# A change to a kernel

A Trainium2 kernel in raw Bass for eight cores. Each change is traced through the code before it is run; then its result is given, and at the end why.

## The inputs

From the reference program:

~~~python
kernel_name = 'mk_dlrm_tower_d1_rec_r8_51d1a9'
~~~

The reference program's inputs, by name, type and shape, before any split over the cores:

~~~text
dense_ctx: float32 [512, 16]
ids: int32 [512, 8]
tbl_0: float32 [1250, 1024]
tbl_1: float32 [1250, 1024]
tbl_2: float32 [1250, 1024]
tbl_3: float32 [1250, 1024]
tbl_4: float32 [12500, 1024]
tbl_5: float32 [1250, 1024]
tbl_6: float32 [1250, 1024]
tbl_7: float32 [1250, 1024]
W_top1: float32 [1040, 512]
b_top1: float32 [512]
W_top2: float32 [512, 256]
b_top2: float32 [256]
W_top3: float32 [256, 1]
L0_rec_Wn1: float32 [1024, 1024]
L0_rec_bn1: float32 [1024]
L0_rec_Wn2: float32 [1024, 1024]
L0_rec_bn2: float32 [1024]
L0_rec_Wa1: float32 [2048, 1024]
L0_rec_ba1: float32 [1024]
L0_rec_Wa2: float32 [1024, 1024]
L0_rec_ba2: float32 [1024]
L0_rec_Wo1: float32 [2048, 1024]
L0_rec_bo1: float32 [1024]
L0_rec_Wo2: float32 [1024, 1024]
L0_rec_bo2: float32 [1024]
L0_rec_not_idx: int32 [2]
L0_rec_and_pairs: int32 [2, 2]
L0_rec_or_pairs: int32 [1, 2]
~~~

## The kernel

This version passes the check below.

~~~python
from contextlib import ExitStack
import concourse.bass as bass
from concourse import mybir
ALU = mybir.AluOpType
ACT = mybir.ActivationFunctionType
AX = mybir.AxisListType
F32 = mybir.dt.float32
F32R = mybir.dt.float32r
I32 = mybir.dt.int32
CORES = 8
P = 128
R = 512 // CORES
H = 1024
KT = H // P
KH = KT // 2
NF = 8
NPAIR = 6
NG = NF // 2
NE = NF + 2
D1, D2, DC = 512, 256, 16
BANK = 512
SQ = 32
HALVES = ((0, KH), (KH, KH))
QUARTERS = ((0, KH), (KT, KH), (KH, KH), (KT + KH, KH))
def by_rows(layer, parts):
    return [(layer, k, n, c, BANK) for k, n in parts for c in (0, BANK)]
UNITS = (by_rows("n1", HALVES) + by_rows("n2", HALVES) + by_rows("a1", QUARTERS) + by_rows("o1", QUARTERS[:3])
         + [("o1", 12, 2, 0, BANK), ("o1", 12, 2, BANK, BANK), ("o1", 14, 2, 0, BANK), ("o1", 14, 2, BANK, BANK),
            ("a2", 0, 2, 0, BANK), ("a2", 2, 2, 0, BANK), ("a2", 4, 2, 0, BANK), ("a2", 6, 2, 0, BANK),
            ("o2", 0, 2, 0, BANK), ("o2", 2, 2, 0, BANK), ("o2", 4, 2, 0, BANK), ("o2", 6, 2, 0, BANK),
            ("a2", 0, 2, BANK, BANK), ("t1", 0, 2, 0, D1), ("a2", 2, 2, BANK, BANK), ("t1", 2, 2, 0, D1),
            ("a2", 4, 2, BANK, BANK), ("a2", 6, 2, BANK, BANK), ("o2", 0, 4, BANK, BANK // 2), ("o2", 4, 4, BANK, BANK // 2),
            ("o2", 0, 4, BANK + BANK // 2, BANK // 2), ("o2", 4, 2, BANK + BANK // 2, BANK // 2), ("o2", 6, 2, BANK + BANK // 2, BANK // 2), ("t1", 4, 2, 0, D1),
            ("t1", 6, 1, 0, D1), ("t1", 7, 1, 0, D1), ("t2", 0, 2, 0, D2), ("t2", 2, 2, 0, D2)])
N_UNIT = len(UNITS)
FIRST = {name: [v[0] for v in UNITS].index(name) for name in ("n1", "n2", "a1", "o1", "a2", "o2", "t1", "t2")}
U_N1, U_N2, U_A1, U_O1, U_A2, U_O2, U_T1, U_T2 = FIRST.values()
SPLIT = [u for u in range(N_UNIT) if UNITS[u][0] not in ("t1", "t2")]
Z_PARTS = ((0, 4), (4, 2), (6, 2))
UNIT = KHUNIT = KH * BANK
RAW_COLUMNS = 9 * UNIT
HI_COLUMNS = 4 * UNIT
IN_FLIGHT = 16
TOP_AT = 20
def unit(layer, row, column):
    return [v[0:2] + v[3:4] for v in UNITS].index((layer, row, column))
U_Z = (unit("o2", 6, 0), unit("o2", 4, BANK), unit("o2", 6, BANK + BANK // 2))
def split_no(u):
    return SPLIT.index(u)
def unit_columns(u):
    return UNITS[u][2] * UNITS[u][4]
def ring_places(units, columns):
    at, after, head = {}, {}, 0
    for u in units:
        n = unit_columns(u)
        if head + n > columns:
            head = 0
        at[u] = head
        after[u] = max([v + 1 for v in at if v != u and at[v] < head + n and head < at[v] + unit_columns(v)], default=0)
        head += n
    return at, after
RAW_AT, RAW_AFTER = ring_places(range(N_UNIT), RAW_COLUMNS)
HI_AT, HI_AFTER = ring_places(SPLIT, HI_COLUMNS)
B_N1, B_N2, B_A1, B_O1, B_A2, B_O2 = range(6)
SEL_N1, SEL_N2, SEL_A1, SEL_O1, SEL_Z = range(5)
N_SEL = 5
N_BIAS = 6
EK = 2 * N_BIAS
X_W = H
X_TIMES = X_W
X_LESS = X_TIMES + 2 * N_SEL
X_COLS = X_LESS + 1
TOP_K = DC + 1
T_1, T_IN = 0, D1
T_COLS = T_IN + R
I_IDS = 0
I_OFFS = I_IDS + NG
I_FIELD = I_OFFS + NG
I_MINE = I_FIELD + NF
I_COLS = I_MINE + 1
C_IDENT, C_SUM = 0, P
C_FIELD_NO = C_SUM + R
C_SECOND = C_FIELD_NO + NF
C_W3 = C_SECOND + 1
C_B2 = C_W3 + D2 // P
C_COLS = C_B2 + D2 // P
WARM_UP = 36
def program(nc, table, ints, consts, extras, top, stream, out):
    V = table.shape[0]
    with ExitStack() as ctx:
        used = [(nc.sbuf_base + 63) // 64 * 64]
        def place(name, shape, dt, at=None):
            size = 4
            for n in shape[1:]:
                size *= n
            if at is None:
                at = used[0]
                used[0] += (size + 31) // 32 * 32
            return nc.alloc_sbuf_tensor_at(name, shape, dt, offset=at)
        def area(size):
            at = used[0]
            used[0] += size
            return at
        at_ring = area(RAW_COLUMNS * 4)
        w_raw = place("w_raw", [P, RAW_COLUMNS], F32, at_ring)
        w_lo = place("w_lo", [P, RAW_COLUMNS], F32R, at_ring)
        w_hi = place("w_hi", [P, HI_COLUMNS], F32R)
        at_x, at_hid = area(2 * H * 4), area(2 * H * 4)
        x = place("x", [P, 2, KT, P], F32R, at_x)
        hid = place("hid", [P, 2, KT, P], F32R, at_hid)
        and1 = [place("and_first", [P, 2, KT, P], F32R, at_x), place("and_second", [P, 2, KT, P], F32R, at_hid)]
        at_rows = [area(H * 4) for _ in range(NG)]
        e_rows = [place(f"e_rows{g}", [P, H], F32, at_rows[g]) for g in range(NG)]
        rest = e_rows[0]
        or1 = place("or1", [P, 2, KT, 2, R], F32R)
        entries = place("entries", [P, KT, NE, R], F32)
        rows_a = place("rows_a", [P, H], F32)
        rows_b = place("rows_b", [P, H], F32, at_rows[2])
        t_rows = place("t_rows", [P, H], F32)
        at_st = area(3 * KT * 2 * R * 4)
        and2 = place("and2", [P, KT, 2, R], F32R, at_st)
        or2 = place("or2", [P, KT, 2, R], F32R, at_st + KT * 2 * R * 4)
        z = place("z", [P, KT, R], F32, at_st + 2 * KT * 2 * R * 4)
        extras_raw = place("extras_raw", [EK, X_COLS], F32, at_st)
        top_sb = place("top_sb", [TOP_K, T_COLS], F32)
        h1 = place("h1", [P, D1 // P, R], F32)
        h2 = place("h2", [P, D2 // P, R], F32)
        ex_hi = place("ex_hi", [EK, X_W], F32R)
        ex = place("ex", [EK, X_W], F32R)
        sel = place("sel", [EK, N_SEL, P], F32R)
        con = place("con", [P, C_COLS], F32)
        y_row = place("y_row", [1, R], F32)
        ints_i = place("ints_i", [P, I_COLS], I32)
        ints_f = place("ints_f", [P, I_COLS], F32)
        e_idx = place("e_idx", [P, NG], I32)
        slot_n0 = place("slot_n0", [P, NPAIR], F32)
        slot_n1 = place("slot_n1", [P, NPAIR], F32)
        slot_in = place("slot_in", [P, NPAIR], F32)
        slot_up = place("slot_up", [P, NPAIR], F32)
        slot_add = place("slot_add", [P, NPAIR], F32)
        slot_no = place("slot_no", [P, NPAIR], F32)
        slot_entry = place("slot_entry", [P, NPAIR], I32)
        slot_is = place("slot_is", [P, NPAIR, NF], F32)
        is_n0 = place("is_n0", [P, NF], F32)
        is_n1 = place("is_n1", [P, NF], F32)
        in_not = place("in_not", [P, NF], F32)
        paired = place("paired", [P, NF], F32)
        unpaired = place("unpaired", [P, NF], F32)
        n_paired = place("n_paired", [P, 1], F32)
        count = place("count", [P, 1], F32)
        inv_count = place("inv_count", [P, 1], F32)
        used_up = place("used_up", [P, NF], F32)
        alone = place("alone", [P, NF], F32)
        w_rest = place("w_rest", [P, NG], F32)
        is_mine = place("is_mine", [P, NF], F32)
        t_pick = place("t_pick", [P, NF], F32)
        t_sum = place("t_sum", [P, 1], F32)
        same = place("same", [P, 1], F32)
        again = place("again", [P, 1], F32)
        t_once = place("t_once", [P, 1], F32)
        w_t = place("w_t", [P, 1], F32)
        nc.sbuf_tensor("fence", [P, used[0] - nc.sbuf_base], mybir.dt.uint8).__enter__()
        acc = [ctx.enter_context(nc.psum_tensor(f"acc{i}", [P, H], F32)) for i in range(2)]
        tps = [ctx.enter_context(nc.psum_tensor(f"tps{i}", [P, KT, P], F32)) for i in range(2)]
        def halved(h):
            return slice(h * KH, (h + 1) * KH)
        sums = [[t[:, h * KH:h * KH + KH // 2, :].rearrange("p k (j b) -> p (k j) b", j=2) for h in range(2)] for t in tps]
        h1_ps = [tps[1][:, f // 2 * KH, f % 2 * R:f % 2 * R + R] for f in range(D1 // P)]
        z_ps = [acc[0][:, 0:BANK], acc[0][:, BANK:BANK + BANK // 2], acc[1][:, 0:BANK // 2]]
        z_tps = [tps[0][:, 0:2, :].rearrange("p k (j b) -> p (k j) b", j=2), tps[0][:, KH, :].rearrange("p (k b) -> p k b", k=2),
                 tps[0][:, 2, :].rearrange("p (k b) -> p k b", k=2)]
        h2_ps = [acc[1 - f][:, BANK:BANK + R] for f in range(D2 // P)]
        y_ps = acc[1][0:1, BANK // 2:BANK // 2 + R]
        ident = con[:, C_IDENT:C_IDENT + P]
        half_sum = con[:, C_SUM:C_SUM + R]
        field_no = con[:, C_FIELD_NO:C_FIELD_NO + NF]
        pair_fields = ints_f[:, I_FIELD + 2:I_FIELD + NF]
        n0, n1 = ints_f[:, I_FIELD:I_FIELD + 1], ints_f[:, I_FIELD + 1:I_FIELD + 2]
        def sem(name):
            return ctx.enter_context(nc.semaphore(name))
        ints_in, consts_in, top_in = sem("ints_in"), sem("consts_in"), sem("top_in")
        extras_in = sem("extras_in")
        raw_in = [sem(f"raw_in{i}") for i in range(IN_FLIGHT)]
        hi_set, lo_set, unit_used = sem("hi_set"), sem("lo_set"), sem("unit_used")
        extras_hi, extras_lo = sem("extras_hi"), sem("extras_lo")
        prep, idx_set, entry_set = sem("prep"), sem("idx_set"), sem("entry_set")
        rows_in = [sem(f"rows_in{g}") for g in range(NG)]
        rest_weights, rest_added = sem("rest_weights"), sem("rest_added")
        emb_tp, emb_set, emb_late = sem("emb_tp"), [sem("emb_set0"), sem("emb_set1")], sem("emb_late")
        x_hi, x_lo = sem("x_hi"), sem("x_lo")
        n1_rows, hid_tp, hid_hi, hid_lo = sem("n1_rows"), sem("hid_tp"), sem("hid_hi"), sem("hid_lo")
        n2_rows, t_tp, t_set = sem("n2_rows"), sem("t_tp"), [sem("t_set0"), sem("t_set1")]
        slot_hi, slot_lo = sem("slot_hi"), sem("slot_lo")
        a1_rows, and_tp, and_hi, and_lo = sem("a1_rows"), sem("and_tp"), sem("and_hi"), sem("and_lo")
        o1_rows, or_tp, or_hi, or_lo = sem("o1_rows"), sem("or_tp"), sem("or_hi"), sem("or_lo")
        z_rows, z_tp, z_set = sem("z_rows"), sem("z_tp"), sem("z_set")
        h1_done, h1_set, h2_done, h2_set = sem("h1_done"), sem("h1_set"), sem("h2_done"), sem("h2_set")
        y_done, y_set, stored = sem("y_done"), sem("y_set"), sem("stored")
        HI, LO = 0, 1
        block = ctx.enter_context(nc.Block())
        @block.sync
        def _(sp):
            sp.dma_start(ints_i[:], ints).then_inc(ints_in, 16)
            at = 0
            for u in range(N_UNIT):
                n = unit_columns(u)
                if u in (1, 2):
                    sp.wait_ge(rows_in[u - 1], 16)
                after = max(RAW_AFTER[u], u - IN_FLIGHT + 1)
                if after > 0:
                    sp.wait_ge(unit_used, after)
                sp.dma_start(w_raw[:, RAW_AT[u]:RAW_AT[u] + n],
                             stream[at:at + P * n].rearrange("(p c) -> p c", p=P)).then_inc(raw_in[u % IN_FLIGHT], 16)
                at += P * n
                if u == TOP_AT:
                    sp.dma_start(top_sb[:], top).then_inc(top_in, 16)
            sp.wait_ge(stored, 16)
        @block.gpsimd
        def _(pool):
            pool.wait_ge(idx_set, 1)
            for g in range(NG):
                pool.indirect_dma_start(e_rows[g][:], None, table, bass.IndirectOffsetOnAxis(ap=e_idx[:, g:g + 1], axis=0),
                                        bounds_check=V - 1, oob_is_err=False).then_inc(rows_in[g], 16)
        @block.tensor
        def _(pe):
            def bank(a, b):
                return acc[a][:, b * BANK:(b + 1) * BANK]
            def part_of(x, part, k0):
                return lambda i: x[:, part, k0 + i, :]
            def both_of(x, k0):
                return lambda i: x[:, k0 + i].rearrange("p j b -> p (j b)")
            def hi_pass(u, dst, x_of, stop=False):
                pe.wait_ge(hi_set, split_no(u) + 1)
                _, _, tiles, _, n = UNITS[u]
                for i in range(tiles):
                    ins = pe.matmul(dst, x_of(i), w_hi[:, HI_AT[u] + i * n:HI_AT[u] + (i + 1) * n], start=False, stop=stop and i == tiles - 1)
                return ins
            def lo_pass(u, dst, x_of, stop=False):
                pe.wait_ge(lo_set, split_no(u) + 1)
                _, _, tiles, _, n = UNITS[u]
                for i in range(tiles):
                    ins = pe.matmul(dst, x_of(i), w_lo[:, RAW_AT[u] + i * n:RAW_AT[u] + (i + 1) * n], start=False, stop=stop and i == tiles - 1)
                return ins
            def bias(dst, n, b, kind, start=True):
                pe.matmul(dst, sel[:, kind, :], ex[:, b * BANK:b * BANK + n], start=start, stop=False)
            def transposes(tp, rows, h, done):
                for k in range(h * KH, (h + 1) * KH):
                    ins = pe.transpose(tp[:, k, :], rows[:, k * P:(k + 1) * P], ident)
                ins.then_inc(done, 1)
            def summed_transposes(dst, rows, done):
                for k in range(KH):
                    ins = pe.matmul(dst[:, k, :], rows[:, k * P:(k + 1) * P], half_sum, start=True, stop=True)
                ins.then_inc(done, 1)
            def busy(n):
                for _ in range(n):
                    pe.transpose(tps[1][:, KT - 1, :], ident, ident)
            pe.wait_ge(consts_in, 16)
            busy(WARM_UP)
            for g in range(NG):
                pe.wait_ge(rows_in[g], 16)
                for h in range(2):
                    if g >= 2:
                        pe.wait_ge(emb_set[h], g - 1)
                    transposes(tps[g % 2], e_rows[g], h, emb_tp)
            pe.wait_ge(extras_lo, 1)
            for b in range(2):
                bias(bank(0, b), BANK, b, SEL_N1)
                bias(bank(1, b), BANK, b, SEL_N2)
            for i in range(4):
                u, h, b = U_N1 + i, i // 2, i % 2
                pe.wait_ge(x_hi, 2 * h + 2)
                hi_pass(u, bank(0, b), part_of(x, HI, h * KH))
                lo_pass(u, bank(0, b), part_of(x, HI, h * KH))
                if i == 3:
                    pe.wait_ge(n1_rows, 1)
                    transposes(tps[0], rows_a, 0, hid_tp)
                pe.wait_ge(x_lo, 2 * h + 2)
                hi_pass(u, bank(0, b), part_of(x, LO, h * KH), h == 1).then_inc(unit_used, 1)
            for i in range(4):
                u, h, b = U_N2 + i, i // 2, i % 2
                pe.wait_ge(hid_hi, h + 1)
                hi_pass(u, bank(1, b), part_of(hid, HI, h * KH))
                lo_pass(u, bank(1, b), part_of(hid, HI, h * KH))
                if i == 0:
                    pe.wait_ge(n1_rows, 2)
                    transposes(tps[0], rows_a, 1, hid_tp)
                    for c in range(2):
                        bias(bank(0, c), BANK, c, SEL_A1)
                if i == 3:
                    pe.wait_ge(n2_rows, 1)
                    transposes(tps[1], t_rows, 0, t_tp)
                pe.wait_ge(hid_lo, h + 1)
                hi_pass(u, bank(1, b), part_of(hid, LO, h * KH), h == 1).then_inc(unit_used, 1)
            for i in range(8):
                u, q, b = U_A1 + i, i // 2, i % 2
                xs, k0 = and1[q % 2], q // 2 * KH
                pe.wait_ge(slot_hi, 2 * q + 2)
                hi_pass(u, bank(0, b), part_of(xs, HI, k0))
                lo_pass(u, bank(0, b), part_of(xs, HI, k0))
                if i == 0:
                    pe.wait_ge(n2_rows, 2)
                    transposes(tps[1], t_rows, 1, t_tp)
                pe.wait_ge(slot_lo, 2 * q + 2)
                hi_pass(u, bank(0, b), part_of(xs, LO, k0), q == 3).then_inc(unit_used, 1)
            for b in range(2):
                bias(bank(1, b), BANK, b, SEL_O1)
            for u in range(U_O1, U_A2):
                _, row, tiles, c0, _ = UNITS[u]
                i, j, b = u - U_O1, row // KT, c0 // BANK
                pe.wait_ge(slot_hi, 9 + j)
                pe.wait_ge(slot_lo, 9 + j)
                xs = both_of(or1[:, j], row % KT)
                hi_pass(u, bank(1, b), xs)
                lo_pass(u, bank(1, b), xs, row + tiles == 2 * KT).then_inc(unit_used, 1)
                if i in (1, 2):
                    pe.wait_ge(a1_rows, i)
                    summed_transposes(sums[0][i - 1], rows_a[:, (i - 1) * BANK:i * BANK], and_tp)
                if i == 3:
                    for c in range(2):
                        pe.matmul(z_ps[c], sel[:, SEL_Z, :], ex[:, c * BANK:c * BANK + (BANK, BANK // 2)[c]], start=True, stop=False)
                if i == 5:
                    pe.wait_ge(top_in, 16)
                    for h in range(2):
                        pe.wait_ge(t_set[h], 1)
                    for f in range(D1 // P):
                        pe.matmul(h1_ps[f], top_sb[:, T_1 + f * P:T_1 + (f + 1) * P], top_sb[:, T_IN:T_IN + R], start=f % 2 == 0, stop=False)
            def a2_unit(u):
                _, k0, tiles, c0, _ = UNITS[u]
                pe.wait_ge(and_hi, k0 // KH + 1)
                pe.wait_ge(and_lo, k0 // KH + 1)
                xs = both_of(and2, k0)
                if c0 == 0:
                    hi_pass(u, z_ps[0], xs)
                    lo_pass(u, z_ps[0], xs).then_inc(unit_used, 1)
                    return
                if k0 == 0:
                    pe.wait_ge(o1_rows, 1)
                    pe.matmul(z_ps[2], sel[:, SEL_Z, :], ex[:, BANK + BANK // 2:H], start=True, stop=False)
                pe.wait_ge(hi_set, split_no(u) + 1)
                for i in range(2 * tiles):
                    at = HI_AT[u] + i * BANK // 2
                    pe.matmul(z_ps[1 + i % 2], xs(i // 2), w_hi[:, at:at + BANK // 2], start=False, stop=False)
                pe.wait_ge(lo_set, split_no(u) + 1)
                for i in range(2 * tiles):
                    at = RAW_AT[u] + i * BANK // 2
                    ins = pe.matmul(z_ps[1 + i % 2], xs(i // 2), w_lo[:, at:at + BANK // 2], start=False, stop=False)
                ins.then_inc(unit_used, 1)
            def or_transposes(h):
                pe.wait_ge(and_lo, 2)
                pe.wait_ge(o1_rows, h + 1)
                summed_transposes(sums[0][h], rows_b[:, h * BANK:(h + 1) * BANK], or_tp)
            def o2_unit(u):
                _, k0, tiles, c0, n = UNITS[u]
                pe.wait_ge(or_hi, k0 // KH + 1)
                pe.wait_ge(or_lo, k0 // KH + 1)
                part = 0 if c0 < BANK else 1 if c0 == BANK else 2
                hi_pass(u, z_ps[part], both_of(or2, k0))
                lo_pass(u, z_ps[part], both_of(or2, k0), u in U_Z).then_inc(unit_used, 1)
            def t1_tile(u, k):
                pe.wait_ge(raw_in[u % IN_FLIGHT], 16 * (u // IN_FLIGHT + 1))
                for f in range(D1 // P):
                    at = RAW_AT[u] + (k - UNITS[u][1]) * D1 + f * P
                    ins = pe.matmul(h1_ps[f], w_raw[:, at:at + P], z[:, k, :], start=False, stop=k == KT - 1 and f % 2 == 1)
                    if k == KT - 1 and f == 1:
                        ins.then_inc(h1_done, 1)
                return ins
            def z_transposes(part):
                k0, tiles = Z_PARTS[part]
                pe.wait_ge(z_rows, part + 1)
                for k in range(tiles):
                    ins = pe.matmul(z_tps[part][:, k, :], rows_a[:, (k0 + k) * P:(k0 + k + 1) * P], half_sum, start=True, stop=True)
                ins.then_inc(z_tp, 1)
            a2_unit(unit("a2", 0, 0))
            or_transposes(0)
            a2_unit(unit("a2", 2, 0))
            or_transposes(1)
            a2_unit(unit("a2", 4, 0))
            a2_unit(unit("a2", 6, 0))
            o2_unit(unit("o2", 0, 0))
            o2_unit(unit("o2", 2, 0))
            o2_unit(unit("o2", 4, 0))
            o2_unit(unit("o2", 6, 0))
            a2_unit(unit("a2", 0, BANK))
            z_transposes(0)
            a2_unit(unit("a2", 2, BANK))
            pe.wait_ge(z_set, 1)
            t1_tile(unit("t1", 0, 0), 0)
            t1_tile(unit("t1", 0, 0), 1).then_inc(unit_used, 1)
            a2_unit(unit("a2", 4, BANK))
            t1_tile(unit("t1", 2, 0), 2)
            t1_tile(unit("t1", 2, 0), 3).then_inc(unit_used, 1)
            a2_unit(unit("a2", 6, BANK))
            o2_unit(unit("o2", 0, BANK))
            o2_unit(unit("o2", 4, BANK))
            o2_unit(unit("o2", 0, BANK + BANK // 2))
            z_transposes(1)
            o2_unit(unit("o2", 4, BANK + BANK // 2))
            o2_unit(unit("o2", 6, BANK + BANK // 2))
            pe.wait_ge(z_set, 2)
            t1_tile(unit("t1", 4, 0), 4)
            z_transposes(2)
            t1_tile(unit("t1", 4, 0), 5)
            pe.wait_ge(z_set, 3)
            t1_tile(unit("t1", 6, 0), 6)
            t1_tile(unit("t1", 7, 0), 7).then_inc(h1_done, 1)
            def t2_product(k, f):
                u = U_T2 + k // 2
                at = RAW_AT[u] + k % 2 * D2 + f * P
                return pe.matmul(h2_ps[f], w_raw[:, at:at + P], h1[:, k, :], start=k == 0, stop=k == D1 // P - 1)
            pe.wait_ge(raw_in[U_T2 % IN_FLIGHT], 16 * (U_T2 // IN_FLIGHT + 1))
            pe.wait_ge(h1_set, 1)
            t2_product(0, 0)
            t2_product(1, 0)
            t2_product(0, 1)
            pe.wait_ge(raw_in[(U_T2 + 1) % IN_FLIGHT], 16 * ((U_T2 + 1) // IN_FLIGHT + 1))
            pe.wait_ge(h1_set, 2)
            t2_product(2, 0)
            t2_product(3, 0).then_inc(h2_done, 1)
            t2_product(1, 1)
            t2_product(2, 1)
            t2_product(3, 1).then_inc(h2_done, 1)
            for f in range(D2 // P):
                pe.wait_ge(h2_set, f + 1)
                ins = pe.matmul(y_ps, con[:, C_W3 + f:C_W3 + f + 1], h2[:, f, :], start=f == 0, stop=f == D2 // P - 1)
            ins.then_inc(y_done, 1)
        @block.scalar
        def _(act):
            act.dma_start(con[:], consts).then_inc(consts_in, 16)
            act.dma_start(extras_raw[:], extras).then_inc(extras_in, 16)
            def weights_hi(u):
                act.wait_ge(raw_in[u % IN_FLIGHT], 16 * (u // IN_FLIGHT + 1))
                if HI_AFTER[u] > 0:
                    act.wait_ge(unit_used, HI_AFTER[u])
                n = unit_columns(u)
                act.copy(w_hi[:, HI_AT[u]:HI_AT[u] + n], w_raw[:, RAW_AT[u]:RAW_AT[u] + n]).then_inc(hi_set, 1)
            def read_out(rows, a, b, func, after, ready):
                cols = slice(b * BANK, (b + 1) * BANK)
                act.wait_ge(unit_used, after)
                act.activation(rows[:, cols], acc[a][:, cols], func).then_inc(ready, 1)
            def entry_hi(dst, entry, tiles, ready):
                act.copy(dst, entries[:, tiles, bass.ds(entry, 1), :]).then_inc(ready, 1)
            def halves_of(x):
                return x[:, HI].rearrange("p k (j b) -> p k j b", j=2)
            act.wait_ge(extras_in, 16)
            act.copy(ex_hi[:], extras_raw[:, 0:X_W])
            act.copy(sel[:].rearrange("p s (j b) -> p (s j) b", j=2),
                     extras_raw[:, X_TIMES:X_LESS].unsqueeze(2).broadcast_to([EK, 2 * N_SEL, R])).then_inc(extras_hi, 1)
            weights_hi(0)
            act.wait_ge(ints_in, 16)
            field = [act.value_load(ints_i[0:1, I_FIELD + j:I_FIELD + j + 1], min_val=0, max_val=NF - 1) for j in range(2)]
            act.wait_ge(entry_set, 1)
            slot = [act.value_load(slot_entry[0:1, s:s + 1], min_val=0, max_val=NE - 1) for s in range(NPAIR)]
            for g in range(NG):
                for h in range(2 if g < 2 else 1):
                    act.wait_ge(emb_tp, 2 * g + h + 1)
                    act.copy(entries[:, halved(h), 2 * g:2 * g + 2, :].rearrange("p k j b -> p k (j b)"),
                             tps[g % 2][:, halved(h), :]).then_inc(emb_set[h], 1)
                if g == 0:
                    act.wait_ge(rest_weights, 1)
                    act.activation(rest[:], rest[:], ACT.Copy, scale=w_rest[:, 0:1]).then_inc(rest_added, 1)
            for h in range(2):
                act.wait_ge(emb_set[h], (NG, 2)[h])
                if h == 1:
                    act.wait_ge(emb_late, 2)
                for j in range(2):
                    entry_hi(halves_of(x)[:, halved(h), j:j + 1, :], field[j], halved(h), x_hi)
                weights_hi(1 + h)
            weights_hi(3)
            weights_hi(4)
            read_out(rows_a, 0, 0, ACT.Relu, U_N1 + 3, n1_rows)
            weights_hi(5)
            act.wait_ge(hid_tp, 1)
            act.copy(hid[:, HI, halved(0), :], tps[0][:, halved(0), :]).then_inc(hid_hi, 1)
            read_out(rows_a, 0, 1, ACT.Relu, U_N1 + 4, n1_rows)
            weights_hi(6)
            weights_hi(7)
            act.wait_ge(hid_tp, 2)
            act.copy(hid[:, HI, halved(1), :], tps[0][:, halved(1), :]).then_inc(hid_hi, 1)
            weights_hi(8)
            weights_hi(9)
            read_out(t_rows, 1, 0, ACT.Tanh, U_N2 + 3, n2_rows)
            weights_hi(10)
            act.wait_ge(t_tp, 1)
            act.copy(entries[:, halved(0), NF:NE, :].rearrange("p k j b -> p k (j b)"), tps[1][:, halved(0), :]).then_inc(t_set[0], 1)
            act.wait_ge(t_set[0], 1)
            for j in range(2):
                entry_hi(halves_of(and1[0])[:, halved(0), j:j + 1, :], slot[2 * j], halved(0), slot_hi)
            read_out(t_rows, 1, 1, ACT.Tanh, U_N2 + 4, n2_rows)
            for j in range(2):
                entry_hi(halves_of(and1[1])[:, halved(0), j:j + 1, :], slot[2 * j + 1], halved(0), slot_hi)
            weights_hi(11)
            act.wait_ge(t_set[1], 1)
            for g in range(2):
                for j in range(2):
                    entry_hi(halves_of(and1[g])[:, halved(1), j:j + 1, :], slot[2 * j + g], halved(1), slot_hi)
                weights_hi(12 + g)
            for j in range(2):
                entry_hi(or1[:, j, :, HI:HI + 1, :], slot[4 + j], slice(0, KT), slot_hi)
                weights_hi(14 + j)
            weights_hi(16)
            weights_hi(17)
            for b in range(2):
                read_out(rows_a, 0, b, ACT.Relu, U_A1 + 7 + b, a1_rows)
                weights_hi(18 + b)
            weights_hi(20)
            for h in range(2):
                act.wait_ge(and_tp, h + 1)
                act.copy(and2[:, halved(h), HI, :], sums[0][h]).then_inc(and_hi, 1)
                weights_hi(21 + h)
            def or_copy(h):
                act.wait_ge(or_tp, h + 1)
                act.activation(or2[:, halved(h), HI, :], sums[0][h], ACT.Relu).then_inc(or_hi, 1)
            def z_copy(part):
                k0, tiles = Z_PARTS[part]
                act.wait_ge(z_tp, part + 1)
                act.copy(z[:, k0:k0 + tiles, :], z_tps[part]).then_inc(z_set, 1)
            for u in range(23, U_A2):
                weights_hi(u)
            weights_hi(unit("a2", 0, 0))
            act.wait_ge(rest_added, NG)
            read_out(rows_b, 1, 0, ACT.Copy, U_A2 - 1 + 0, o1_rows)
            weights_hi(unit("a2", 2, 0))
            read_out(rows_b, 1, 1, ACT.Copy, U_A2 - 1 + 1, o1_rows)
            weights_hi(unit("a2", 4, 0))
            or_copy(0)
            weights_hi(unit("a2", 6, 0))
            or_copy(1)
            weights_hi(unit("o2", 0, 0))
            weights_hi(unit("o2", 2, 0))
            weights_hi(unit("o2", 4, 0))
            weights_hi(unit("o2", 6, 0))
            weights_hi(unit("a2", 0, BANK))
            weights_hi(unit("a2", 2, BANK))
            z_copy(0)
            weights_hi(unit("a2", 4, BANK))
            weights_hi(unit("a2", 6, BANK))
            weights_hi(unit("o2", 0, BANK))
            weights_hi(unit("o2", 4, BANK))
            weights_hi(unit("o2", 0, BANK + BANK // 2))
            weights_hi(unit("o2", 4, BANK + BANK // 2))
            weights_hi(unit("o2", 6, BANK + BANK // 2))
            z_copy(1)
            z_copy(2)
            for h in range(2):
                act.wait_ge(h1_done, h + 1)
                act.activation(h1[:, 2 * h:2 * h + 2, :], tps[1][:, h * KH, :].rearrange("p (f b) -> p f b", f=2),
                               ACT.Relu).then_inc(h1_set, 1)
            for f in range(D2 // P):
                act.wait_ge(h2_done, f + 1)
                act.activation(h2[:, f, :], h2_ps[f], ACT.Relu, bias=con[:, C_B2 + f:C_B2 + f + 1]).then_inc(h2_set, 1)
            act.wait_ge(y_done, 1)
            act.copy(y_row[:], y_ps).then_inc(y_set, 1)
            act.wait_ge(y_set, 1)
            act.dma_start(out.rearrange("b o -> o b"), y_row[:]).then_inc(stored, 16)
        @block.vector
        def _(dve):
            links = [0]
            def link(ins):
                links[0] += 1
                ins.then_inc(prep, 1)
                dve.wait_ge(prep, links[0])
            def weights_lo(u):
                dve.wait_ge(hi_set, split_no(u) + 1)
                n = unit_columns(u)
                dve.tensor_tensor(w_lo[:, RAW_AT[u]:RAW_AT[u] + n], w_raw[:, RAW_AT[u]:RAW_AT[u] + n], w_hi[:, HI_AT[u]:HI_AT[u] + n].bitcast(F32),
                                  ALU.subtract).then_inc(lo_set, 1)
            def entry_lo(dst, hi, entry, tiles, ready):
                dve.tensor_tensor(dst, entries[:, tiles, bass.ds(entry, 1), :], hi.bitcast(F32), ALU.subtract).then_inc(ready, 1)
            def halves_of(x, part):
                return x[:, part].rearrange("p k (j b) -> p k j b", j=2)
            def add_rest(n):
                dve.wait_ge(rest_added, n)
                if n < NG:
                    dve.wait_ge(rows_in[n], 16)
                else:
                    dve.wait_ge(n2_rows, 2)
                rows, w = (e_rows[n], w_rest[:, n:n + 1]) if n < NG else (t_rows, w_t)
                dve.scalar_tensor_tensor(out=rest[:], in0=rows[:], scalar=w[:, 0:1], in1=rest[:],
                                         op0=ALU.mult, op1=ALU.add).then_inc(rest_added, 1)
            dve.wait_ge(ints_in, 16)
            dve.tensor_tensor(e_idx[:], ints_i[:, I_IDS:I_IDS + NG], ints_i[:, I_OFFS:I_OFFS + NG], ALU.add).then_inc(idx_set, 1)
            link(dve.tensor_copy(ints_f[:], ints_i[:]))
            dve.tensor_scalar(slot_n0[:], pair_fields, n0, None, ALU.is_equal)
            dve.tensor_scalar(slot_up[:], pair_fields, -1.0, float(NE - 1), ALU.mult, ALU.add)
            link(dve.tensor_scalar(slot_n1[:], pair_fields, n1, None, ALU.is_equal))
            link(dve.tensor_tensor(slot_in[:], slot_n0[:], slot_n1[:], ALU.max))
            link(dve.tensor_tensor(slot_add[:], slot_in[:], slot_up[:], ALU.mult))
            link(dve.tensor_tensor(slot_add[:], slot_add[:], slot_n0[:], ALU.subtract))
            link(dve.tensor_tensor(slot_no[:], slot_add[:], pair_fields, ALU.add))
            dve.tensor_copy(slot_entry[:], slot_no[:]).then_inc(entry_set, 1)
            dve.wait_ge(consts_in, 16)
            dve.tensor_scalar(is_n0[:], field_no, n0, None, ALU.is_equal)
            dve.tensor_scalar(is_n1[:], field_no, n1, None, ALU.is_equal)
            dve.tensor_tensor(same[:], n0, n1, ALU.is_equal)
            dve.tensor_scalar(is_mine[:], field_no, ints_f[:, I_MINE:I_MINE + 1], None, ALU.is_equal)
            link(dve.tensor_tensor(slot_is[:], pair_fields.unsqueeze(2).broadcast_to([P, NPAIR, NF]),
                                   field_no.unsqueeze(1).broadcast_to([P, NPAIR, NF]), ALU.is_equal))
            dve.tensor_tensor(in_not[:], is_n0[:], is_n1[:], ALU.max)
            dve.scalar_tensor_tensor(out=again[:], in0=same[:], scalar=-1.0, in1=con[:, C_SECOND:C_SECOND + 1], op0=ALU.mult, op1=ALU.mult)
            link(dve.tensor_reduce(paired[:], slot_is[:].rearrange("p s f -> p f s"), AX.X, ALU.max))
            dve.tensor_scalar(unpaired[:], paired[:], -1.0, 1.0, ALU.mult, ALU.add)
            dve.tensor_tensor(used_up[:], paired[:], in_not[:], ALU.max)
            link(dve.tensor_reduce(n_paired[:], paired[:], AX.X, ALU.add))
            dve.tensor_tensor(t_pick[:], is_mine[:], unpaired[:], ALU.mult)
            link(dve.tensor_scalar(count[:], n_paired[:], -1.0, float(NF + NPAIR // 2), ALU.mult, ALU.add))
            dve.tensor_reduce(t_sum[:], t_pick[:], AX.X, ALU.add)
            link(dve.reciprocal(inv_count[:], count[:]))
            dve.scalar_tensor_tensor(out=t_once[:], in0=again[:], scalar=1.0, in1=inv_count[:], op0=ALU.add, op1=ALU.mult)
            link(dve.tensor_scalar(alone[:], used_up[:], 0.0, inv_count[:, 0:1], ALU.is_equal, ALU.mult))
            by_pair = alone[:].rearrange("p (g j) -> p g j", j=2)
            dve.tensor_tensor(w_t[:], t_sum[:], t_once[:], ALU.mult)
            dve.tensor_copy(w_rest[0:R, :], by_pair[0:R, :, 0])
            dve.tensor_copy(w_rest[R:P, :], by_pair[R:P, :, 1]).then_inc(rest_weights, 1)
            dve.wait_ge(rest_weights, 1)
            dve.wait_ge(extras_hi, 1)
            dve.scalar_tensor_tensor(out=ex[:], in0=ex_hi[:].bitcast(F32), scalar=extras_raw[:, X_LESS:X_LESS + 1],
                                     in1=extras_raw[:, 0:X_W], op0=ALU.mult, op1=ALU.add).then_inc(extras_lo, 1)
            field = [dve.value_load(ints_i[0:1, I_FIELD + j:I_FIELD + j + 1], min_val=0, max_val=NF - 1) for j in range(2)]
            weights_lo(0)
            add_rest(1)
            dve.wait_ge(entry_set, 1)
            slot = [dve.value_load(slot_entry[0:1, s:s + 1], min_val=0, max_val=NE - 1) for s in range(2)]
            for g in range(2, NG):
                dve.wait_ge(emb_tp, 2 * g + 2)
                dve.tensor_copy(entries[:, halved(1), 2 * g:2 * g + 2, :].rearrange("p k j b -> p k (j b)"),
                                tps[g % 2][:, halved(1), :]).then_inc(emb_late, 1)
                if g == 2:
                    add_rest(2)
            for h in range(2):
                dve.wait_ge(emb_set[h], (NG, 2)[h])
                if h == 1:
                    dve.wait_ge(emb_late, 2)
                for j in range(2):
                    dve.wait_ge(x_hi, 2 * h + j + 1)
                    entry_lo(halves_of(x, LO)[:, halved(h), j:j + 1, :], halves_of(x, HI)[:, halved(h), j:j + 1, :],
                             field[j], halved(h), x_lo)
                weights_lo(1 + h)
            weights_lo(3)
            add_rest(3)
            slot += [dve.value_load(slot_entry[0:1, s:s + 1], min_val=0, max_val=NE - 1) for s in range(2, 3)]
            weights_lo(4)
            slot += [dve.value_load(slot_entry[0:1, s:s + 1], min_val=0, max_val=NE - 1) for s in range(3, 4)]
            weights_lo(5)
            slot += [dve.value_load(slot_entry[0:1, s:s + 1], min_val=0, max_val=NE - 1) for s in range(4, NPAIR)]
            dve.wait_ge(hid_hi, 1)
            dve.tensor_tensor(hid[:, LO, halved(0), :], tps[0][:, halved(0), :], hid[:, HI, halved(0), :].bitcast(F32),
                              ALU.subtract).then_inc(hid_lo, 1)
            weights_lo(6)
            weights_lo(7)
            dve.wait_ge(hid_hi, 2)
            dve.tensor_tensor(hid[:, LO, halved(1), :], tps[0][:, halved(1), :], hid[:, HI, halved(1), :].bitcast(F32),
                              ALU.subtract).then_inc(hid_lo, 1)
            weights_lo(8)
            weights_lo(9)
            weights_lo(10)
            def and_lo_part(g, h):
                for j in range(2):
                    dve.wait_ge(slot_hi, 4 * h + 2 * g + j + 1)
                    entry_lo(halves_of(and1[g], LO)[:, halved(h), j:j + 1, :], halves_of(and1[g], HI)[:, halved(h), j:j + 1, :],
                             slot[2 * j + g], halved(h), slot_lo)
            and_lo_part(0, 0)
            and_lo_part(1, 0)
            dve.wait_ge(t_tp, 2)
            dve.tensor_copy(entries[:, halved(1), NF:NE, :].rearrange("p k j b -> p k (j b)"), tps[1][:, halved(1), :]).then_inc(t_set[1], 1)
            dve.wait_ge(t_set[1], 1)
            weights_lo(11)
            for g in range(2):
                and_lo_part(g, 1)
                weights_lo(12 + g)
            for j in range(2):
                dve.wait_ge(slot_hi, 9 + j)
                entry_lo(or1[:, j, :, LO:LO + 1, :], or1[:, j, :, HI:HI + 1, :], slot[4 + j], slice(0, KT), slot_lo)
                weights_lo(14 + j)
            for u in range(16, 20):
                weights_lo(u)
                if u == 18:
                    add_rest(NG)
            weights_lo(20)
            for h in range(2):
                dve.wait_ge(and_hi, h + 1)
                dve.tensor_tensor(and2[:, halved(h), LO, :], sums[0][h], and2[:, halved(h), HI, :].bitcast(F32),
                                  ALU.subtract).then_inc(and_lo, 1)
                weights_lo(21 + h)
            def or_rest(h):
                dve.wait_ge(or_hi, h + 1)
                dve.scalar_tensor_tensor(out=or2[:, halved(h), LO, :], in0=sums[0][h], scalar=0.0,
                                         in1=or2[:, halved(h), HI, :].bitcast(F32), op0=ALU.max, op1=ALU.subtract).then_inc(or_lo, 1)
            def z_read_out(part):
                k0, tiles = Z_PARTS[part]
                cols = slice(k0 * P, (k0 + tiles) * P)
                dve.wait_ge(unit_used, U_Z[part] + 1)
                dve.scalar_tensor_tensor(out=rows_a[:, cols], in0=z_ps[part], scalar=inv_count[:, 0:1], in1=rest[:, cols],
                                         op0=ALU.mult, op1=ALU.add).then_inc(z_rows, 1)
            for u in range(23, U_A2):
                weights_lo(u)
            weights_lo(unit("a2", 0, 0))
            weights_lo(unit("a2", 2, 0))
            weights_lo(unit("a2", 4, 0))
            or_rest(0)
            weights_lo(unit("a2", 6, 0))
            or_rest(1)
            weights_lo(unit("o2", 0, 0))
            weights_lo(unit("o2", 2, 0))
            weights_lo(unit("o2", 4, 0))
            weights_lo(unit("o2", 6, 0))
            weights_lo(unit("a2", 0, BANK))
            dve.wait_ge(rest_added, NG + 1)
            z_read_out(0)
            weights_lo(unit("a2", 2, BANK))
            weights_lo(unit("a2", 4, BANK))
            weights_lo(unit("a2", 6, BANK))
            weights_lo(unit("o2", 0, BANK))
            weights_lo(unit("o2", 4, BANK))
            weights_lo(unit("o2", 0, BANK + BANK // 2))
            z_read_out(1)
            weights_lo(unit("o2", 4, BANK + BANK // 2))
            weights_lo(unit("o2", 6, BANK + BANK // 2))
            z_read_out(2)
def kernel(**inputs):
    import numpy as np
    import concourse.bacc as bacc
    from concourse.bass_utils import run_bass_kernel_spmd
    a = {n: np.asarray(v) for n, v in inputs.items()}
    tables = [a[f"tbl_{f}"] for f in range(NF)]
    offsets = np.cumsum([0] + [t.shape[0] for t in tables[:-1]])
    rec = {n: a["L0_rec_" + n] for n in ("Wn1", "bn1", "Wn2", "bn2", "Wa1", "ba1", "Wa2", "ba2", "Wo1", "bo1", "Wo2", "bo2")}
    fields = np.concatenate([a["L0_rec_not_idx"], a["L0_rec_and_pairs"].reshape(-1), a["L0_rec_or_pairs"].reshape(-1)])
    def by_place(v):
        return np.concatenate([v[:, 0::2], v[:, 1::2]], axis=0)
    second = np.repeat(np.arange(2), R)[:, None]
    consts = np.concatenate([np.eye(P), np.tile(np.eye(R), (2, 1)), np.tile(np.arange(NF), (P, 1)), second,
                             a["W_top3"].reshape(-1, P).T, a["b_top2"].reshape(-1, P).T], axis=1).astype(np.float32)
    times = np.zeros((N_BIAS, N_SEL, 2), np.float32)
    for kind, row in ((SEL_N1, B_N1), (SEL_N2, B_N2), (SEL_A1, B_A1)):
        times[row, kind, :] = 1
    for kind, row, n in ((SEL_O1, B_O1, 1), (SEL_Z, B_A2, 2), (SEL_Z, B_O2, 1)):
        times[row, kind, 0] = n
    biases = np.zeros((N_BIAS, H), np.float32)
    for row, b in ((B_N1, rec["bn1"]), (B_N2, rec["bn2"]), (B_A1, rec["ba1"]), (B_O1, rec["bo1"]), (B_A2, rec["ba2"]),
                   (B_O2, rec["bo2"])):
        biases[row] = b
    top = np.zeros((TOP_K, T_IN), np.float32)
    top[:DC, T_1:T_1 + D1], top[DC, T_1:T_1 + D1] = a["W_top1"][H:], a["b_top1"]
    weights = {"n1": rec["Wn1"], "n2": rec["Wn2"], "a1": rec["Wa1"], "o1": rec["Wo1"], "a2": rec["Wa2"], "o2": rec["Wo2"],
               "t1": a["W_top1"][:H], "t2": a["W_top2"]}
    parts = [weights[name][k * P:(k + n) * P, c:c + m].reshape(n, P, m).transpose(1, 0, 2).reshape(-1) for name, k, n, c, m in UNITS]
    shared = {
        "table": np.concatenate(tables), "consts": consts, "stream": np.concatenate(parts),
        "extras": np.concatenate([np.tile(np.concatenate([biases, times.reshape(N_BIAS, -1)], axis=1), (2, 1)),
                                  np.repeat([0, -1], N_BIAS)[:, None]], axis=1).astype(np.float32),
    }
    in_maps = []
    for c in range(CORES):
        rows = slice(c * R, (c + 1) * R)
        ids = a["ids"][rows]
        in_maps.append({
            **shared,
            "ints": np.concatenate([by_place(ids), by_place(np.tile(offsets, (R, 1))), np.tile(fields, (P, 1)),
                                    np.repeat(fields[:2], R)[:, None]], axis=1).astype(ids.dtype),
            "top": np.concatenate([top, np.concatenate([a["dense_ctx"][rows].T, np.ones((1, R), np.float32)])], axis=1),
        })
    nc = bacc.Bacc("TRN2", target_bir_lowering=False, num_devices=1)
    order = ("table", "ints", "consts", "extras", "top", "stream")
    args = [nc.dram_tensor(n, in_maps[0][n].shape, mybir.dt.from_np(in_maps[0][n].dtype), kind="ExternalInput").ap() for n in order]
    out = nc.dram_tensor("out", (R, 1), F32, kind="ExternalOutput").ap()
    program(nc, *args, out)
    results = run_bass_kernel_spmd(nc, in_maps, core_ids=list(range(CORES))).results
    return np.concatenate([r["out"] for r in results], axis=0)
~~~

## The check

Each version is built for the chip and then run in the instruction-level simulator with its race detector on. The run must end, and the outputs must be finite and agree with the reference within bounds. A version can fail by a data race, a semaphore race, a deadlock, NaN or inf, wrong values, a read of memory that it has not written, or a refusal by the build. The simulator fills memory that was never written with NaN and refuses most reads of bytes that still belong to an earlier tile.

## Change 1, to the kernel above

~~~diff
--- before.py
+++ after.py
@@ -35,7 +35,7 @@
 N_UNIT = len(UNITS)
 FIRST = {name: [v[0] for v in UNITS].index(name) for name in ("n1", "n2", "a1", "o1", "a2", "o2", "t1", "t2")}
 U_N1, U_N2, U_A1, U_O1, U_A2, U_O2, U_T1, U_T2 = FIRST.values()
-SPLIT = [u for u in range(N_UNIT) if UNITS[u][0] not in ("t1", "t2")]
+SPLIT = [u for u in range(N_UNIT) if UNITS[u][0] != "t2" and (UNITS[u][0] != "t1" or UNITS[u][1] < KH)]
 Z_PARTS = ((0, 4), (4, 2), (6, 2))
 UNIT = KHUNIT = KH * BANK
 RAW_COLUMNS = 9 * UNIT
@@ -116,6 +116,8 @@
         entries = place("entries", [P, KT, NE, R], F32)
         rows_a = place("rows_a", [P, H], F32)
         rows_b = place("rows_b", [P, H], F32, at_rows[2])
+        rows_h1 = place("rows_h1", [P, D1], F32, at_rows[1])
+        z_split = place("z_split", [P, KH, 2, R], F32R, at_rows[3])
         t_rows = place("t_rows", [P, H], F32)
         at_st = area(3 * KT * 2 * R * 4)
         and2 = place("and2", [P, KT, 2, R], F32R, at_st)
@@ -170,6 +172,7 @@
         z_tps = [tps[0][:, 0:2, :].rearrange("p k (j b) -> p (k j) b", j=2), tps[0][:, KH, :].rearrange("p (k b) -> p k b", k=2),
                  tps[0][:, 2, :].rearrange("p (k b) -> p k b", k=2)]
         h2_ps = [acc[1 - f][:, BANK:BANK + R] for f in range(D2 // P)]
+        h1_rows_ps = acc[0][:, 0:D1]
         y_ps = acc[1][0:1, BANK // 2:BANK // 2 + R]
         ident = con[:, C_IDENT:C_IDENT + P]
         half_sum = con[:, C_SUM:C_SUM + R]
@@ -194,6 +197,7 @@
         a1_rows, and_tp, and_hi, and_lo = sem("a1_rows"), sem("and_tp"), sem("and_hi"), sem("and_lo")
         o1_rows, or_tp, or_hi, or_lo = sem("o1_rows"), sem("or_tp"), sem("or_hi"), sem("or_lo")
         z_rows, z_tp, z_set = sem("z_rows"), sem("z_tp"), sem("z_set")
+        z_hi, z_lo, h1_rows = sem("z_hi"), sem("z_lo"), sem("h1_rows")
         h1_done, h1_set, h2_done, h2_set = sem("h1_done"), sem("h1_set"), sem("h2_done"), sem("h2_set")
         y_done, y_set, stored = sem("y_done"), sem("y_set"), sem("stored")
         HI, LO = 0, 1
@@ -356,6 +360,24 @@
                 part = 0 if c0 < BANK else 1 if c0 == BANK else 2
                 hi_pass(u, z_ps[part], both_of(or2, k0))
                 lo_pass(u, z_ps[part], both_of(or2, k0), u in U_Z).then_inc(unit_used, 1)
+            def t1_rows(u):
+                _, k0, tiles, _, _ = UNITS[u]
+                if k0 == 0:
+                    pe.wait_ge(z_hi, 1)
+                    pe.wait_ge(z_lo, 1)
+                pe.wait_ge(hi_set, split_no(u) + 1)
+                for i in range(tiles):
+                    at = HI_AT[u] + i * D1
+                    pe.matmul(h1_rows_ps, z_split[:, k0 + i].rearrange("p j b -> p (j b)"), w_hi[:, at:at + D1], start=k0 + i == 0, stop=False)
+                pe.wait_ge(lo_set, split_no(u) + 1)
+                for i in range(tiles):
+                    at = RAW_AT[u] + i * D1
+                    ins = pe.matmul(h1_rows_ps, z_split[:, k0 + i].rearrange("p j b -> p (j b)"), w_lo[:, at:at + D1], start=False, stop=k0 + i == KH - 1)
+                return ins
+            def h1_transposes():
+                pe.wait_ge(h1_rows, 1)
+                for f in range(D1 // P):
+                    pe.matmul(h1_ps[f], rows_h1[:, f * P:(f + 1) * P], half_sum, start=False, stop=False)
             def t1_tile(u, k):
                 pe.wait_ge(raw_in[u % IN_FLIGHT], 16 * (u // IN_FLIGHT + 1))
                 for f in range(D1 // P):
@@ -383,24 +405,22 @@
             a2_unit(unit("a2", 0, BANK))
             z_transposes(0)
             a2_unit(unit("a2", 2, BANK))
-            pe.wait_ge(z_set, 1)
-            t1_tile(unit("t1", 0, 0), 0)
-            t1_tile(unit("t1", 0, 0), 1).then_inc(unit_used, 1)
+            t1_rows(unit("t1", 0, 0)).then_inc(unit_used, 1)
             a2_unit(unit("a2", 4, BANK))
-            t1_tile(unit("t1", 2, 0), 2)
-            t1_tile(unit("t1", 2, 0), 3).then_inc(unit_used, 1)
+            t1_rows(unit("t1", 2, 0)).then_inc(unit_used, 1)
             a2_unit(unit("a2", 6, BANK))
             o2_unit(unit("o2", 0, BANK))
+            h1_transposes()
             o2_unit(unit("o2", 4, BANK))
             o2_unit(unit("o2", 0, BANK + BANK // 2))
             z_transposes(1)
             o2_unit(unit("o2", 4, BANK + BANK // 2))
             o2_unit(unit("o2", 6, BANK + BANK // 2))
-            pe.wait_ge(z_set, 2)
+            pe.wait_ge(z_set, 1)
             t1_tile(unit("t1", 4, 0), 4)
             z_transposes(2)
             t1_tile(unit("t1", 4, 0), 5)
-            pe.wait_ge(z_set, 3)
+            pe.wait_ge(z_set, 2)
             t1_tile(unit("t1", 6, 0), 6)
             t1_tile(unit("t1", 7, 0), 7).then_inc(h1_done, 1)
             def t2_product(k, f):
@@ -530,11 +550,16 @@
             weights_hi(unit("o2", 4, 0))
             weights_hi(unit("o2", 6, 0))
             weights_hi(unit("a2", 0, BANK))
+            weights_hi(unit("t1", 0, 0))
             weights_hi(unit("a2", 2, BANK))
-            z_copy(0)
+            act.wait_ge(z_tp, 1)
+            act.copy(z_split[:, :, HI, :], z_tps[0]).then_inc(z_hi, 1)
+            weights_hi(unit("t1", 2, 0))
             weights_hi(unit("a2", 4, BANK))
             weights_hi(unit("a2", 6, BANK))
             weights_hi(unit("o2", 0, BANK))
+            act.wait_ge(unit_used, unit("a2", 4, BANK) + 1)
+            act.copy(rows_h1[:], h1_rows_ps).then_inc(h1_rows, 1)
             weights_hi(unit("o2", 4, BANK))
             weights_hi(unit("o2", 0, BANK + BANK // 2))
             weights_hi(unit("o2", 4, BANK + BANK // 2))
@@ -706,7 +731,11 @@
             weights_lo(unit("a2", 0, BANK))
             dve.wait_ge(rest_added, NG + 1)
             z_read_out(0)
+            weights_lo(unit("t1", 0, 0))
             weights_lo(unit("a2", 2, BANK))
+            dve.wait_ge(z_hi, 1)
+            dve.tensor_tensor(z_split[:, :, LO, :], z_tps[0], z_split[:, :, HI, :].bitcast(F32), ALU.subtract).then_inc(z_lo, 1)
+            weights_lo(unit("t1", 2, 0))
             weights_lo(unit("a2", 4, BANK))
             weights_lo(unit("a2", 6, BANK))
             weights_lo(unit("o2", 0, BANK))
~~~

### Trace

1. Hunks in diff order.
- `SPLIT` gains the t1 units with row below KH, which moves `split_no`, `HI_AT` and `HI_AFTER`.
- New aliases: `rows_h1` at `at_rows[1]` and `z_split` at `at_rows[3]`.
- `h1_rows_ps` is `acc[0][:, 0:D1]`, bank 0 of acc0.
- New semaphores: `z_hi`, `z_lo`, `h1_rows`.
- PE gains `t1_rows` and `h1_transposes`. Four `t1_tile` calls go, and the `z_set` waits become 1 and 2.
- ACT gains two `weights_hi` calls and copies to `z_split` and `rows_h1`. `z_copy(0)` goes.
- DVE gains two `weights_lo` calls and the `z_split` LO subtraction.

2. Unit numbers. n1 is 0-3, n2 4-7, a1 8-15, o1 16-25, a2 first columns 26-29, o2 first columns 30-33. Then a2(0) is 34, t1(0) 35, a2(2) 36, t1(2) 37, a2(4) 38, a2(6) 39. The o2 tails are 40-44, t1(4) 45, t1(6) 46, t1(7) 47, t2 48-49. `SPLIT` is now exactly 0..44, so `split_no(u)` = u. ACT issues hi for 34, 35, 36, 37, 38, 39, 40, 41 and on, and DVE issues lo in the same order. Both counters therefore keep their meaning at the first, middle and last trips: `hi_set` 36 means unit 35, and 45 means unit 44.

3. Hi ring, 8192 columns. Units 0-21 take 2048 each, so 22 lands at 4096, 25 at 7168, 26 at 0, 27 at 1024, 33 at 7168. Then 34 is at 0, 35 at 1024, 36 at 2048, 37 at 3072, 38 at 4096, 39 at 5120, 40 at 6144, 41 at 7168, 42 at 0, 43 at 1024 (512 columns), 44 at 1536. `HI_AFTER` is 28 for 35, 29 for 36, 30 for 37, 31 for 38, 35 for 42, and 36 for both 43 and 44.

4. Does PE use units in numeric order? It does not: 34, 36, 35, 38, 37, 39, 40. `unit_used` therefore reads 35, 36, 37, 38, 39, 40, 41. Units 43 and 44 overwrite unit 35's hi columns, but their own wait for 36 is met by unit 36, before `t1_rows` reads unit 35. That looks like a write under a live read. However, ACT has earlier executed `act.wait_ge(unit_used, unit("a2", 4, BANK) + 1)`, which is 39. Count 39 is reached only by the last matmul of unit 37, so units 0..38 are all finished. This wait stands before `weights_hi` of 41-44 on the same queue, and it closes the hole.

5. Raw ring, 18432 columns. 35 sits at 3072 and 37 at 5120. 45 sits at 12288 and 49 at 14848, so nothing later overlays 35 or 37. The in-flight bound at u=49 asks for 34, still in the ordered region. `w_lo` overwrites raw 35 and 37 only after `hi_set`, and the remaining raw reads are of t1 units 45-47 and of t2, which are not split.

6. `z_split` bytes: 4·2·64·4 = 2048 within a 4096-byte slot. Its slot held `e_rows[3]`, last read by `add_rest(3)` and by PE transposes. ACT passed `act.wait_ge(rest_added, NG)`: increments are ACT 1, then `add_rest` 2, 3, 4, so reaching 4 covers e_rows 1, 2 and 3. The PE reads precede unit 0 on its in-order matmul stream, whose `unit_used` ACT has waited on. `rows_h1` (2048 bytes over `e_rows[1]`) closes by the same two waits. `rest` is at `at_rows[0]` and `rows_b` at `at_rows[2]`, both untouched.

7. Who writes `z_split` before it is read? ACT writes HI from `z_tps[0]` after `z_tp` 1. DVE waits `z_hi` 1 and writes LO. PE waits on both before its first read. `z_tps[0]` is [P, 4, 64], equal to the destination slices. The DVE operation has one PSUM input and one SBUF input, within the Trainium skill's PSUM page limit of one tensor from PSUM. ACT and DVE read the same bank, but `z_hi` orders them.

8. Could `t1_rows` destroy z part 0 in acc0 bank 0? `z_read_out(0)` increments `z_rows`, PE transposes and gives `z_tp`, ACT gives `z_hi`, and `t1_rows` waits for it. The readout is over. Its `start=True` clears one bank, as the PSUM page says; `z_ps[1]` is in bank 1 and `z_ps[2]` in acc1, so their open groups survive.

9. Accumulation. Unit 35: hi k=0 starts, hi k=1 adds, lo k=0,1 add. Unit 37: hi k=2,3, then lo k=2,3 with stop at 3. Stationary is 128 columns (64 HI rows, 64 LO rows), moving 512 columns: one bank. All operands are F32R.

10. Readout. After count 39 ACT reads acc0 bank 0 while PE goes on with units 39 and 40, which write acc0 bank 1 and acc1 bank 0. No bank is shared. `h1_transposes` waits `h1_rows` 1, contracts 128 rows with `half_sum` and so adds HI and LO halves into [128, 64]. It adds to `h1_ps` with start=False. Those were opened at o1 `i == 5` with dense context and bias, and nothing between touches tps[1]. The values agree with the old sum.

11. Later reuse of tps[0]: `z_transposes(2)` writes `tps[0][:, 2, :]`, the bank that DVE read for LO. PE already waited for `z_lo`, so the removed `z_set` 1 wait is replaced. `z_copy(1)` and `z_copy(2)` now give `z_set` 1 and 2, and PE waits for 1 before tiles 4 and 5, and for 2 before 6 and 7. z[:, 0:4] is never written, and `t1_tile` now runs only for k of 4 and above.

12. Is there a cycle? ACT does hi 34, 35, 36, then waits `z_tp` 1. PE reaches it after unit 34 and `z_rows` 1, and DVE has lo 34 before `z_read_out(0)`. DVE waits `z_hi` after lo 36, and PE unit 36 needs only that. ACT's wait for 39 needs hi and lo through 38, and ACT has already issued hi through 40. DVE needs hi 39 and 40, also issued. PE then waits `h1_rows`, which depends on count 39 only. Each chain ends.

13. Weighing. Riskiest is the ring reuse by units 43 and 44 against out-of-order `unit_used`; ACT's wait for 39 closes it. Aliases, banks, counts and sums hold up. The forecast is that the version passes.

Verdict before the run: it passes the check (chance of passing: 91 in 100).

### Result

The version passed the check. It also gave the right result on a Trainium2 chip.

## Why change 1 passed

A near version deadlocked:

~~~text
DeadlockException: Deadlock detected!
simulate(): machine quiescent with 36 timeline(s) still parked — deadlock:
  core 0 I-1338: parked on SemWait { wait: SyncWait { sync_type: semaphore, id: 159, ant_name: Some("z_tp"), wait_mode: sem_ge_imm, wait_value: Some(3), wait_reg: None }, receive_overhead_ns: 8 }
  core 0 I-1717: parked on SemWait { wait: SyncWait { sync_type: semaphore, id: 122, ant_name: Some("unit_used"), wait_mode: sem_ge_imm, wait_value: Some(45), wait_reg: None }, receive_overhead_ns: 7 }
[cut]
~~~

From that version to this one:

~~~diff
--- before.py
+++ after.py
@@ -198,5 +198,5 @@
         o1_rows, or_tp, or_hi, or_lo = sem("o1_rows"), sem("or_tp"), sem("or_hi"), sem("or_lo")
         z_rows, z_tp, z_set = sem("z_rows"), sem("z_tp"), sem("z_set")
-        z_hi, z_lo, h1_part, h1_rows = sem("z_hi"), sem("z_lo"), sem("h1_part"), sem("h1_rows")
+        z_hi, z_lo, h1_rows = sem("z_hi"), sem("z_lo"), sem("h1_rows")
         h1_done, h1_set, h2_done, h2_set = sem("h1_done"), sem("h1_set"), sem("h2_done"), sem("h2_set")
         y_done, y_set, stored = sem("y_done"), sem("y_set"), sem("stored")
@@ -408,5 +408,5 @@
             t1_rows(unit("t1", 0, 0)).then_inc(unit_used, 1)
             a2_unit(unit("a2", 4, BANK))
-            t1_rows(unit("t1", 2, 0)).then_inc(h1_part, 1)
+            t1_rows(unit("t1", 2, 0)).then_inc(unit_used, 1)
             a2_unit(unit("a2", 6, BANK))
             o2_unit(unit("o2", 0, BANK))
@@ -559,5 +559,5 @@
             weights_hi(unit("a2", 6, BANK))
             weights_hi(unit("o2", 0, BANK))
-            act.wait_ge(h1_part, 1)
+            act.wait_ge(unit_used, unit("a2", 4, BANK) + 1)
             act.copy(rows_h1[:], h1_rows_ps).then_inc(h1_rows, 1)
             weights_hi(unit("o2", 4, BANK))
@@ -733,7 +733,7 @@
             z_read_out(0)
             weights_lo(unit("t1", 0, 0))
+            weights_lo(unit("a2", 2, BANK))
             dve.wait_ge(z_hi, 1)
             dve.tensor_tensor(z_split[:, :, LO, :], z_tps[0], z_split[:, :, HI, :].bitcast(F32), ALU.subtract).then_inc(z_lo, 1)
-            weights_lo(unit("a2", 2, BANK))
             weights_lo(unit("t1", 2, 0))
             weights_lo(unit("a2", 4, BANK))
~~~

The easiest place to break is the shared count `unit_used`: every wait on it takes units by number, so each of units 0 to 44 must add one. `t1_rows(unit("t1", 2, 0)).then_inc(unit_used, 1)` keeps this true for unit 37. PE's order 34, 36, 35, 38, 37 also lets counts run ahead of unit numbers. ACT's `act.wait_ge(unit_used, unit("a2", 4, BANK) + 1)` asks for 39, which unit 37 supplies, so units 0 to 38 are finished before ACT copies `h1_rows_ps` into `rows_h1` and before w_hi columns of unit 35 are reused by 43 and 44.

In the near version unit 37 raised `h1_part` instead. After unit 44 the count was 44. `z_read_out(1)` asks for 42 and was met one unit late, by unit 42. `z_read_out(2)` asks for 45, the parked value; it is the only wait in the code that asks `unit_used` for 45. It never raised `z_rows` to 3, so `z_transposes(2)` never raised `z_tp` to 3, the other parked wait, which only `z_copy(2)` on ACT makes. The order of `weights_lo(unit("a2", 2, BANK))` and the `z_hi` wait closes no cycle, since `z_hi` does not need that unit's lo part. The rule, that a wait for a count above all increments never ends, comes from the code and the message.

The trace in hindsight. The forecast was right. Step 4 decided it: the completion order 34, 36, 35, 38, 37 gives counts 35 to 39, and the wait for 39 covers unit 35. Step 12 covers the cycles but follows the count only as far as 39; it does not add up the final 45 for `z_read_out(2)`, where the near version stopped. Step 2's numbering and step 4's increments supply that total, 45 units each adding one. Recounted hi places, raw places and `rest_added` values agree. The result settles the alias, accumulation and ring doubts for the simulator, and the chip run gave the right result too. No step rested on a left-out line.

To carry over. When a change moves a unit's completion increment to another semaphore or reorders units, add up the shared count to its last wait, and check for each wait by unit number which units the count really covers in the issue order of PE.
